# Compressed interaction layers and a DLRM top MLP over gathered embeddings

A Trainium2 kernel in raw Bass, and a series of changes to it. Each change is traced through the code, then its result is given.

Pool gathers embedding rows, the sync queue lays them out through DRAM scratch, and ten blocks pass through three interaction layers in the step order of BEGUN. For each step the factor rows are put into a ring of three two-bank PSUM slots in `factor`, by Tensor spreads or Scalar puts. The Vector engine and, from SBUF, Pool multiply them with the field tiles, the Tensor engine contracts the products into `acc`, and the Scalar engine applies relu and relays the result for the next layer. The first 128 samples run their top MLP early, in the ring slot of TOP_FACTOR, through the seven TOP_ITEMS. Per-engine programs (VECTOR, TENSOR, SCALAR) are computed from the constants, LOADS is itself a constant, and counting semaphores such as `vz_ready`, `vz_used`, `early_ps` and `early_done` order the engines.

## The inputs

The reference program's inputs, by name, type and shape:

~~~text
dense_ctx: float32 [512, 16]
ids: int32 [512, 32]
tbl_0: float32 [1250, 16]
tbl_1: float32 [1250, 16]
tbl_2: float32 [1250, 16]
tbl_3: float32 [125000, 16]
tbl_4: float32 [1000, 16]
tbl_5: float32 [125000, 16]
tbl_6: float32 [1000, 16]
tbl_7: float32 [1000, 16]
tbl_8: float32 [1250, 16]
tbl_9: float32 [1000, 16]
tbl_10: float32 [1000, 16]
tbl_11: float32 [125000, 16]
tbl_12: float32 [12500, 16]
tbl_13: float32 [125000, 16]
tbl_14: float32 [1000, 16]
tbl_15: float32 [1000, 16]
tbl_16: float32 [12500, 16]
tbl_17: float32 [1250, 16]
tbl_18: float32 [1250, 16]
tbl_19: float32 [1250, 16]
tbl_20: float32 [1000, 16]
tbl_21: float32 [12500, 16]
tbl_22: float32 [12500, 16]
tbl_23: float32 [1250, 16]
tbl_24: float32 [125000, 16]
tbl_25: float32 [12500, 16]
tbl_26: float32 [125000, 16]
tbl_27: float32 [1250, 16]
tbl_28: float32 [1250, 16]
tbl_29: float32 [12500, 16]
tbl_30: float32 [1250, 16]
tbl_31: float32 [1250, 16]
W_top1: float32 [208, 512]
b_top1: float32 [512]
W_top2: float32 [512, 256]
b_top2: float32 [256]
W_top3: float32 [256, 1]
L0_rec_W0: float32 [32, 32, 64]
L0_rec_W1: float32 [32, 64, 64]
L0_rec_W2: float32 [32, 64, 64]
~~~

## The kernel

This version passes the check below. Parts that the changes do not touch are left out, as marked.

~~~python
from contextlib import ExitStack
import concourse.bass as bass
from concourse import mybir
F32 = mybir.dt.float32
I32 = mybir.dt.int32
ALU = mybir.AluOpType
ACT = mybir.ActivationFunctionType
AX_X = mybir.AxisListType.X
P = 128
BATCH, FIELDS, DIM, HID = 512, 32, 16, 64
CHUNK = 32
N = CHUNK * DIM
PAIR = 2 * N
PAIRS = BATCH // (2 * CHUNK)
STREAMS = 2
MREP = 4
HROWS = P // MREP
TILES = FIELDS // MREP
HHALF = HID // HROWS
L0TILES = FIELDS // 2 // MREP
QUART = 4
GATHERS = 2 * CHUNK // QUART
F_TOP1, F_TOP2 = 512, 256
TOP_LOADS = 11 * 16
NARROW_PAIRS = 2
EARLY_PAIRS = 2
EARLY = 2 * EARLY_PAIRS * CHUNK
LATE_HALF = (PAIRS - EARLY_PAIRS) * CHUNK
LATE = 2 * LATE_HALF
BLOCKS = [(pair, half * N, N, half * GATHERS // 2, GATHERS // 2) for pair in range(NARROW_PAIRS) for half in range(2)]
BLOCKS += [(pair, 0, PAIR, 0, GATHERS) for pair in range(NARROW_PAIRS, PAIRS)]
LAST = len(BLOCKS) - 1
HALVES = [b for b, block in enumerate(BLOCKS) if block[2] == N]
def stream(b):
    return BLOCKS[b][0] % STREAMS
def by_field(b):
    return int(BLOCKS[b][0] >= NARROW_PAIRS)
def scratch_copies(b):
    return 1 if b in DIRECT or by_field(b) else 2
def blocks_before(b):
    return [a for a in range(b) if BLOCKS[a][0] == BLOCKS[b][0] - STREAMS]
def turn(b):
    return sum(1 for a in range(b) if stream(a) == stream(b))
BEGUN = [(0, 0), (1, 0), (0, 1), (2, 0), (0, 2), (1, 1), (0, 3), (1, 2), (2, 1), (2, 2), (1, 3), (0, 4), (0, 5),
    (2, 3), (1, 4), (1, 5), (2, 4), (0, 6), (2, 5), (0, 7), (1, 6), (1, 7), (0, 8), (2, 6), (2, 7), (0, 9), (1,
    8), (1, 9), (2, 8), (2, 9)]
INSIDE = {}
TOP_STEP = (2, 4)
TOP_AT = (-4, -4, -3, -3, -1, 0, 2)
TOP_ITEMS = [("top1", m) for m in range(F_TOP1 // P)] + [("top2", m) for m in range(F_TOP2 // P)] + [("y", 0)]
TOP_FACTOR = (("top", 0), 0)
DIRECT = (0,)
BURST = (1, 2, 3)
SPREAD = [(1, 0), (2, 3), (1, 4), (1, 5), (1, 9)]
HALF = [(2, 0), (1, 2), (2, 2), (1, 3), (2, 4), (1, 7), (2, 7)]
POOL_TILES = {(1, 0): 0, (2, 0): 0, (1, 1): 1, (2, 1): 0, (1, 2): 0, (2, 2): 0, (1, 3): 0, (2, 3): 3, (1, 4): 1,
    (1, 5): 5, (2, 4): 3, (2, 5): 4, (1, 6): 4, (1, 7): 3, (2, 6): 4, (2, 7): 5, (1, 8): 6, (1, 9): 4, (2, 8): 3,
    (2, 9): 6}
FIRST_GATHERS = 21
GATHERS_IN = {(0, 1): (2,), (0, 2): (11,), (1, 1): (1,), (0, 3): (7,), (0, 4): (24,), (0, 5): (15,), (2, 3): (2,
    0, 1), (1, 4): (2,), (1, 5): (10, 0, 0, 2, 0), (2, 4): (3, 0, 0), (0, 6): (2,), (2, 5): (7, 0, 0, 0), (1, 6):
    (0, 1, 0, 2), (1, 7): (3, 4, 0), (0, 8): (8,)}
PACED = {12: 1, 13: 2, 14: 4, 17: 5, 18: 6, 19: 7, 20: 8, 22: 9, 24: 11, 25: 14, 26: 15, 28: 16, 29: 17, 30: 18,
    31: 19, 33: 20, 36: 24, 37: 25, 38: 26, 39: 27, 40: 28, 43: 30, 44: 31, 45: 32, 46: 33, 47: 34, 48: 36, 49:
    37, 51: 38, 53: 40, 54: 41, 56: 43, 57: 44, 59: 45, 60: 46, 61: 47, 62: 48, 63: 49, 64: 51, 67: 53, 68: 54,
    69: 55, 70: 57, 71: 58, 73: 59, 74: 60, 75: 61, 78: 62, 79: 63, 82: 64, 85: 69, 87: 71, 88: 72, 91: 73, 93:
    74, 97: 78, 99: 80, 102: 83, 104: 84, 106: 85, 107: 86, 109: 87, 112: 96, 114: 97, 117: 99, 119: 100, 121:
    102, 122: 103, 125: 104, 126: 105, 127: 106}
BEHIND_SPREAD = {10: 1, 11: 3, 15: 4, 24: 5, 26: 6, 36: 7, 43: 8, 45: 9, 55: 10, 61: 11, 80: 12, 85: 13, 93: 14}
AFTER_ROW = (8,)
PAIRED = [(2, 0), (1, 1), (1, 2), (2, 1), (2, 2), (1, 3), (2, 3)]
TURN_LEAD, TURN_STEP = 4, 1
SPLIT = {8: (3, 3, 2), 7: (3, 2, 2), 6: (3, 3), 5: (3, 2), 4: (2, 2), 3: (3,), 2: (2,)}
SPLIT_LAST = {8: (3, 2, 2, 1), 7: (3, 2, 1, 1), 6: (2, 2, 1, 1), 5: (2, 2, 1), 4: (2, 1, 1), 3: (2, 1), 2: (1, 1)}
VTILES = 9
WARMING = 0
PRING = 4
FRING = 3
RRING = 3
GRING = 4
IN_FLIGHT = 3
IN_FLIGHT_DIRECT = 3
LOADS = [('scratch', 0), ('fields', 0), ('scratch', 1), ('operands', 1), ('fields', 1), ('scratch', 2),
    ('operands', 2), ('scratch', 3), ('operands', 3), ('fields', 2), ('scratch', 4), ('operands', 4), ('fields',
    3), ('scratch', 5), ('operands', 5), ('fields', 4), ('fields', 5), ('weights', 0), ('early', 0), ('scratch', 6), ('operands', 6),
    ('scratch', 7), ('operands', 7), ('fields', 6), ('fields', 7), ('scratch', 8), ('operands', 8), ('scratch',
    9), ('operands', 9), ('fields', 8), ('fields', 9)]
OWN, ACROSS = -1, L0TILES
DIRECT_FACTORS = [(OWN, 0), (1, 2), (3, ACROSS)]
def fields_order(b):
    return range(TILES) if not POOL_TILES[(1, b)] else [0, 1, 6, 2, 3, 7, 4, 5]
def first_factor(step):
    held = {0: lambda b: len(DIRECT_FACTORS) if b in DIRECT else HHALF if b in BURST else 1}
    return sum(held.get(layer, lambda b: HHALF)(b) for layer, b in BEGUN[:BEGUN.index(step)])
def apart(step):
    return step[0] == 0 and step[1] in BURST and first_factor(step) % FRING == FRING - 1
def vector_units(step):
    layer, b = step
    if layer == 0:
        if b in DIRECT:
            return [(0, 0, 1), (0, 1, 2), (0, 3, 1), (0, L0TILES, 1)]
        if apart(step):
            return [(0, t, 1) for t in range(L0TILES)]
        return [(0, 0, 2), (0, 2, 2)]
    units = [(0, t, 2) for t in range(0, TILES, 2)] if b in HALVES else [(0, 0, 3), (0, 3, 3), (0, 6, 2)]
    t = 0
    for nt in (SPLIT if step != BEGUN[-1] else SPLIT_LAST)[TILES - POOL_TILES[step]]:
        units.append((1, t, nt))
        t += nt
    assert t == TILES - POOL_TILES[step]
    return units
def pool_units(step):
    layer, b = step
    if layer == 0:
        return [(0, L0TILES)] if b not in DIRECT else []
    return [(1, t) for t in range(TILES - POOL_TILES[step], TILES)]
def tensor_units(step):
    v, p = len(vector_units(step)), len(pool_units(step))
    if step[0] == 0:
        return [("v", u) for u in range(v)] + [("p", u) for u in range(p)]
# ... lines 121 to 130 left out
def vector_program():
    program = []
    for step in BEGUN:
        mine = [(step, u) for u in range(len(vector_units(step)))]
        if step in INSIDE:
            at = next(i for i, (outer, u) in enumerate(program)
                      if outer == BEGUN[BEGUN.index(step) - 1] and u == INSIDE[step])
            program[at:at] = mine
        else:
            program += mine
    return program
def tensor_program():
    program = []
    for step in BEGUN:
        mine = [(step, who, u) for who, u in tensor_units(step)]
        if step in INSIDE:
            at = program.index((BEGUN[BEGUN.index(step) - 1], "v", INSIDE[step]))
            program[at:at] = mine
        else:
            program += mine
    for step, g in FACTORS:
        if (step in SPREAD or step in HALF or burst(step)) and g == 1:
            continue
        if step in SPREAD or step in HALF or spread_from_gathered(step) or burst(step):
            turns = range(L0TILES) if burst(step) else [L0TILES - 1]
            for t in turns:
                after = turn_after(step, t) if burst(step) else spread_after(step, g)
                made = VECTOR[after - 1]
                at = program.index((made[0], "v", made[1])) + 1 if after else 0
                while program[at][1] in ("spread", "wave", "turn"):
                    at += 1
                program.insert(at, (step, "turn", t) if t < L0TILES - 1 else (step, "spread", g))
            if spread_from_gathered(step):
                program.insert(at - 1 if step == BEGUN[0] and g == 1 else at, (step, "wave", g))
    for n, (what, m) in enumerate(TOP_ITEMS):
        made = VECTOR[top_after(n) - 1]
        at = program.index((made[0], "v", made[1])) + 1
        while program[at][1] in ("spread", "top1", "top2"):
            at += 1
        program.insert(at, (TOP_FACTOR[0], what, m))
    for step in PAIRED:
        at = max(i for i, item in enumerate(program) if item[0] == step and item[1] in ("v", "p")) + 2
        program.insert(at, (step, "join", 0))
    return program
VECTOR = vector_program()
def vectors_to(step):
    return max(i for i, (of, _) in enumerate(VECTOR) if of == step) + 1
def source(step):
    return step[0] - 1, step[1]
def spread_from_gathered(step):
    return step[0] == 0 and step[1] in DIRECT
def burst(step):
    return step[0] == 0 and step[1] in BURST
def factor_entries(step, u):
    g, t, _ = vector_units(step)[u]
    if burst(step):
        return [(step, 0), (step, 1)]
    if spread_from_gathered(step):
        g = next(e for e, held in enumerate(DIRECT_FACTORS) if t in held)
    return [(step, g)]
FACTORS = list(dict.fromkeys(entry for step, u in VECTOR for entry in factor_entries(step, u)))
FACTORS.insert(FACTORS.index((TOP_STEP, 0)), TOP_FACTOR)
def top_after(n):
    return VECTOR.index((TOP_STEP, 0)) + TOP_AT[n]
FACTOR_USED = [top_after(len(TOP_ITEMS) - 1) + 1 if entry == TOP_FACTOR else max(i for i, (step, u) in enumerate(VECTOR)
                   if entry in factor_entries(step, u)) + 1
               for entry in FACTORS]
def factor_free(entry):
    e = FACTORS.index(entry)
    wide = [FACTOR_USED[f] for f in range(e) if FACTORS[f][0] != entry[0] and apart(FACTORS[f][0])]
    return max(wide + [FACTOR_USED[e - FRING] if e >= FRING else 0])
def behind_top(entry):
    return FACTORS.index(entry) - FRING == FACTORS.index(TOP_FACTOR)
def spread_free(step):
    return max(factor_free((step, g)) for g in range(HHALF))
def turn_after(step, t):
    return max(spread_free(step), VECTOR.index((step, 0)) - TURN_LEAD + t * TURN_STEP)
def spread_after(step, g):
    if spread_from_gathered(step):
        return max(factor_free((step, g)), max(0, VECTOR.index((step, 0)) - 2))
    if step in HALF:
        return max(factor_free((step, 0)), min(vectors_to(source(step)) + 1, VECTOR.index((step, 0))))
    return max(spread_free(step), min(vectors_to(source(step)) + 1, VECTOR.index((step, 0))))
TENSOR = tensor_program()
ORDER = sorted(BEGUN, key=lambda step: max(i for i, (of, who, u) in enumerate(TENSOR) if of == step and who != "join"))
POOLS = [(step, u) for step in BEGUN for u in range(len(pool_units(step)))]
POOLS_USED = [(step, u) for step, who, u in TENSOR if who == "p"]
assert VECTOR == [(step, u) for step, who, u in TENSOR if who == "v"]
assert sorted(POOLS) == sorted(POOLS_USED)
def pools_to(step):
    return max([i + 1 for i, (of, _) in enumerate(POOLS) if of == step], default=0)
def pools_used_to(step):
    return max([i + 1 for i, (of, _) in enumerate(POOLS_USED) if of == step], default=0)
SPREADS = [(step, g) for step, who, g in TENSOR if who == "spread"]
JOINED = [step for step, who, g in TENSOR if who == "join"]
WAVES = [(step, g) for step, who, g in TENSOR if who == "wave"]
COPIED = [step for step in BEGUN if step in SPREAD and pool_units(step)]
def places():
    at, out = 0, []
    for step, u in VECTOR:
        nt = vector_units(step)[u][2]
        if at + nt > VTILES:
            at = 0
        over = [j for j, (first, tiles, _) in enumerate(out) if first < at + nt and at < first + tiles]
        out.append((at, nt, over[-1] + 1 if over else 0))
        at += nt
    return out
PLACES = places()
PLANE = [entry for entry in POOLS if entry[0][0]]
PRODUCT_USED = [POOLS_USED.index(entry) + 1 for entry in PLANE]
COLUMNS = [0]
for _step, _u in VECTOR:
    COLUMNS.append(COLUMNS[-1] + vector_units(_step)[_u][2] * BLOCKS[_step[1]][2])
def sum_places():
    places, due = {}, list(ORDER)
    for i in range(len(VECTOR)):
        while due and vectors_to(due[0]) <= i + 1 and COLUMNS[i + 1] - COLUMNS[vectors_to(due[0])] >= 6 * PAIR:
            places.setdefault(i, []).append(due.pop(0))
    return places, due
SUMS_AFTER, SUMS_LAST = sum_places()
TOP_LAG = PAIR
RELU_LAG, JOIN_LAG, SPREAD_LAG, RELAY_LAG, OWN_LEAD = PAIR, PAIR, PAIR, 9 * PAIR, 2 * PAIR
def scalar_program():
    due = []
    for step in BEGUN:
        if step in PAIRED:
            due.append((COLUMNS[vectors_to(step)] + RELU_LAG, "fold", step, 0))
        due.append((COLUMNS[vectors_to(step)] + (JOIN_LAG if step in PAIRED else 0) + RELU_LAG, "relu", step, 0))
        for g in range(HHALF if step[0] else 0 if burst(step) else 1):
            free = COLUMNS[factor_free((step, g))]
            if spread_from_gathered(step):
                due.append((COLUMNS[spread_after(step, 0)], "own", step, 0))
            elif step in SPREAD:
                if step in COPIED and g == 1:
                    due.append((COLUMNS[spread_after(step, g)] + SPREAD_LAG, "copy", step, g))
            elif step[0]:
                if step not in HALF or g == 1:
                    due.append((max(free, COLUMNS[vectors_to(source(step))] + RELAY_LAG), "put", step, g))
            else:
                first = COLUMNS[VECTOR.index((step, 0))]
                due.append((max(free, first - OWN_LEAD), "put", step, g))
    relus = [item for item in due if item[1] in ("fold", "relu")]
    puts, late = sorted((item for item in due if item not in relus), key=lambda item: FACTORS.index(item[2:])), 0
    for k, (at, *work) in enumerate(puts):
        late = max(late, at)
        puts[k] = (late, *work)
    tops = [(COLUMNS[top_after(n)] + TOP_LAG, what, TOP_FACTOR[0], m) for n, (what, m) in enumerate(TOP_ITEMS)]
    due = tops + relus + puts
    return [work for _, *work in sorted(due, key=lambda item: item[0])]
SCALAR = scalar_program()
PUT = [(step, g) for what, step, g in SCALAR if what == "put"]
assert [step for what, step, g in SCALAR if what == "relu"] == ORDER
assert [step for what, step, g in SCALAR if what == "copy"] == COPIED
def cin_dlrm(nc, table, ids, first_row, unit, pairs, turned, across, w0a, w0b, w0c, w1, w2, wt1, bt1, wt2,
             bt2, wt3, wt1_dense, dense, out):
    with ExitStack() as ctx:
        def sb(name, shape, dt=F32):
            return ctx.enter_context(nc.sbuf_tensor(name, shape, dt))
        def ps(name, shape):
            return ctx.enter_context(nc.psum_tensor(name, shape, F32))
        def sem(name):
            return ctx.enter_context(nc.semaphore(name))
        fields_dram = [nc.dram_tensor(f"fields{b}", (2 * FIELDS, block[2]), F32).ap()
                       for b, block in enumerate(BLOCKS)]
        ids_sb = sb("ids_sb", [P, PAIRS * GATHERS], I32)
        first_sb = sb("first_sb", [P, 2], I32)
        index = sb("index", [P, PAIRS * GATHERS], I32)
        gathered = sb("gathered", [P, GRING, GATHERS, DIM])
        own = [sb(f"own{s}", [P, PAIR]) for s in range(STREAMS)]
        rotated = sb("rotated", [P, L0TILES, PAIR])
        opposite = [sb(f"opposite{s}", [P, PAIR // QUART]) for s in range(STREAMS)]
        fields = [sb(f"fields_sb{s}", [P, TILES, PAIR]) for s in range(STREAMS)]
        hidden = [sb(f"hidden{s}", [P, HHALF, PAIR]) for s in range(STREAMS)]
        relu_out = [sb(f"relu_out{n}", [P, N]) for n in range(RRING)]
        vz = sb("vz", [P, VTILES, PAIR])
# ... lines 306 to 340 left out
        index_ready = sem("index_ready")
        rows_in = [sem(f"rows_in{b}") for b in range(len(BLOCKS))]
        scratch_in = [[sem(f"scratch_in{b}_{c}") for c in range(scratch_copies(b))] for b in range(len(BLOCKS))]
        own_in = [sem(f"own_in{s}") for s in range(STREAMS)]
        rotated_in = [sem(f"rotated_in{t}") for t in range(L0TILES)]
# ... lines 346 to 355 left out
        relu_done, sums_done = sem("relu_done"), sem("sums_done")
        relayed = {(step, g): sem(f"relayed{step[0]}_{step[1]}_{g}") for step in BEGUN
                   if step[0] and step not in SPREAD for g in range(HHALF) if g or step not in HALF}
        top1_wave, top1_ps = sem("top1_wave"), sem("top1_ps")
        top1_done = [sem(f"top1_done{m}") for m in range(F_TOP1 // P)]
        top2_ps, top2_done = sem("top2_ps"), [[sem(f"top2_done{m}_{h}") for h in range(2)] for m in range(2)]
        early_in, early_ps, early_done = sem("early_in"), sem("early_ps"), sem("early_done")
        y_ps, y_done, out_done = sem("y_ps"), sem("y_done"), sem("out_done")
        def factor_of(step, g):
            half = BLOCKS[step[1]][2] // 2
            return factor[FACTORS.index((step, g)) % FRING][:, :, 0:half]
        def acc_of(step, ab):
            return acc[ab * HID:(ab + 1) * HID, ORDER.index(step) % 2, 0:BLOCKS[step[1]][2] // 2]
        def relu_of(step):
            return relu_out[ORDER.index(step) % RRING][:, 0:BLOCKS[step[1]][2] // 2]
        def hidden_of(step, g):
            _, col, cols, _, _ = BLOCKS[step[1]]
            return hidden[stream(step[1])][:, g, col:col + cols]
        def slot_of(step, held):
            g = next(e for e, of in enumerate(DIRECT_FACTORS) if held in of)
            half = BLOCKS[step[1]][2] // 2
            at = DIRECT_FACTORS[g].index(held) * half
            return factor[FACTORS.index((step, g)) % FRING][:, :, at:at + half]
        def burst_banks(step):
            a, b = (FACTORS.index((step, g)) % FRING for g in range(2))
            return factors[:, 2 * a:2 * a + 4, :] if b == a + 1 else factors[:, :, :]
        def burst_bank(step, q):
            return factors[:, 2 * sorted(FACTORS.index((step, g)) % FRING for g in range(2))[q // 2] + q % 2, :]
        def quarter_rows(b):
            pair, _, _, first, rows = BLOCKS[b]
            return gathered[:, pair % GRING, first:first + rows, :].rearrange("p b d -> p (b d)")
        def rotated_count(b):
            return 16 * sum(1 for a in range(b + 1) if a not in DIRECT + BURST)
        def operands_in(b):
            return 16 * sum(1 for a in range(b + 1) if a not in DIRECT and stream(a) == stream(b))
        def landed(b):
            return 16 * (turn(b) + 1)
        def second_half(b):
            return b not in DIRECT and b - 1 not in DIRECT and BLOCKS[b - 1][0] == BLOCKS[b][0]
        def relayed_halves(step):
            return [1] if step in HALF else range(HHALF)
        def pools_read(step):
            return max([pools_to(of) for of in BEGUN[:BEGUN.index(step)]
                        if of[0] and pool_units(of) and stream(of[1]) == stream(step[1])], default=0)
        def half_batch(h):
            return slice(h * LATE_HALF, (h + 1) * LATE_HALF)
        def top1_bank(m):
            return factor[m // 2][:, m % 2, 0:LATE]
        def top2_bank(m, h):
            return acc[:, 1, half_batch(0)] if (m, h) == (1, 1) else factor[2][:, m, half_batch(h)]
        def early_bank(n):
            return factor[FACTORS.index(TOP_FACTOR) % FRING][:, n, :]
        block = ctx.enter_context(nc.Block())
        @block.sync
        def _(sp):
# ... lines 411 to 423 left out
            sp.dma_start(bt2_sb[:, :], bt2).then_inc(top_in, 16)
            def scratch(b):
                pair, _, _, first, rows = BLOCKS[b]
                sp.wait_ge(rows_in[b], 16 * rows)
# ... lines 428 to 473 left out
            def field_tiles(b):
# ... lines 475 to 483 left out
                for k, t in enumerate(order):
# ... lines 485 to 488 left out
                    if k >= flying:
                        sp.wait_ge(fields_in[s][order[k - flying]], landed(b))
                    sp.dma_start(fields[s][:, t, col:col + cols], each).then_inc(fields_in[s][t], 16)
            def top_weights():
                sp.dma_start(wt1_sb, wt1[0:2 * HID, :]).then_inc(top_in, 16)
                for ab in range(2):
                    sp.dma_start(wt1c_sb[ab * HID:(ab + 1) * HID, :], wt1[2 * HID:3 * HID, :]).then_inc(top_in, 16)
                sp.dma_start(dense_sb, dense[:, EARLY:]).then_inc(top_in, 16)
                sp.dma_start(wt1e_sb[:, :], wt1[2 * HID:, :]).then_inc(top_in, 16)
                sp.dma_start(early2[HID:HID + DIM, :], dense[0:DIM, 0:EARLY]).then_inc(top_in, 16)
                sp.dma_start(wt1_dense_sb, wt1_dense).then_inc(top_in, 16)
                sp.dma_start(wt2_sb, wt2.rearrange("(m p) n -> p m n", p=P)).then_inc(top_in, 16)
            def early_sums():
                last = max(b for b, block in enumerate(BLOCKS) if block[0] < EARLY_PAIRS)
                for layer in range(3):
                    sp.wait_ge(sums_done, max(ORDER.index((layer, b)) for b in range(last + 1)) + 1)
                    to, first = (early2, 0) if layer == 2 else (early01, layer * HID)
                    for ab in range(2):
                        sp.dma_start(to[first:first + HID, ab * (EARLY // 2):(ab + 1) * (EARLY // 2)],
                                     feats[layer][ab * HID:(ab + 1) * HID, 0:EARLY_PAIRS, :]
                                     .rearrange("p c j -> p (c j)")).then_inc(early_in, 16)
            for what, b in LOADS:
# ... lines 511 to 518 left out
                else:
                    field_tiles(b)
            sp.wait_ge(early_done, len(TOP_ITEMS))
            sp.dma_start(out[0:EARLY, :].rearrange("(c a j) o -> o a c j", a=2, j=CHUNK),
                         early_y[:, :].rearrange("o (a c j) -> o a c j", a=2, j=CHUNK)).then_inc(out_done, 16)
# ... lines 524 to 534 left out
        def _(pool):
            def rows_landed(i):
                pair, j = divmod(i, GATHERS)
                b, first = next((b, first) for b, (of, _, _, first, rows) in enumerate(BLOCKS)
                                if of == pair and first <= j < first + rows)
                pool.wait_ge(rows_in[b], 16 * (j - first + 1))
            def gather(i):
# ... lines 542 to 561 left out
                if i in PACED:
                    pool.wait_ge(vz_used, PACED[i])
                if i in BEHIND_SPREAD:
                    pool.wait_ge(factor_spread, BEHIND_SPREAD[i])
                if i == NARROW_PAIRS * GATHERS:
                    pool.wait_ge(index_ready, 2)
# ... lines 568 to 570 left out
            def opposite_product(step):
                _, col, cols, _, _ = BLOCKS[step[1]]
                s, quarter, at = stream(step[1]), cols // QUART, col // QUART
                pool.wait_ge(opposite_in[s], operands_in(step[1]))
                if step[1] - 1 not in DIRECT:
                    pool.wait_ge(pz_used, pools_used_to((0, step[1] - 1)))
                nc.gpsimd.tensor_tensor(oz[:, 0:quarter], quarter_rows(step[1]),
                                        opposite[s][:, at:at + quarter],
                                        ALU.mult).then_inc(pz_ready, 1)
# ... lines 580 to 616 left out
        def _(dve):
# ... lines 618 to 688 left out
            def dim_sums(step):
                layer, b = step
                pair, col, cols, _, _ = BLOCKS[b]
                first, count = col // DIM // 2, cols // DIM // 2
                dve.wait_ge(relu_done, ORDER.index(step) + 1)
                nc.vector.tensor_reduce(feats[layer][:, pair, first:first + count],
                                        relu_of(step).rearrange("p (b d) -> p b d", d=DIM),
                                        op=ALU.add, axis=AX_X).then_inc(sums_done, 1)
            for i in range(len(VECTOR)):
                product(i)
                for done in SUMS_AFTER.get(i, []):
# ... lines 700 to 703 left out
            for m in range(1, F_TOP1 // P, 2):
                dve.wait_ge(top1_ps, m + 1)
                nc.vector.tensor_scalar(top1[:, m, 0:LATE], top1_bank(m), bt1_sb[:, m:m + 1], 0.0,
                                        op0=ALU.add, op1=ALU.max).then_inc(top1_done[m], 1)
            dve.wait_ge(top2_ps, 3)
            nc.vector.tensor_scalar(top2[:, 1, half_batch(1)], top2_bank(1, 1), bt2_sb[:, 1:2], 0.0,
                                    op0=ALU.add, op1=ALU.max).then_inc(top2_done[1][1], 1)
            dve.wait_ge(y_ps, 1)
            nc.vector.tensor_copy(y_sb, acc[:, 0, 0:LATE_HALF // 2]).then_inc(y_done, 1)
        @block.scalar
        def _(act):
            def put_factor(step, g):
                _, col, cols, _, _ = BLOCKS[step[1]]
                s = stream(step[1])
                if factor_free((step, g)):
                    act.wait_ge(vz_ready, factor_free((step, g)))
                if behind_top((step, g)):
                    act.wait_ge(early_done, len(TOP_ITEMS))
                if step[0] == 0:
                    act.wait_ge(own_in[s], operands_in(step[1]))
                    src = own[s][:, col:col + cols]
                else:
                    act.wait_ge(relayed[step, g], 32)
                    src = hidden_of(step, g)
                nc.scalar.activation(factor_of(step, g), src.rearrange("p (a n) -> p a n", a=2),
                                     ACT.Copy).then_inc(factor_put, 1)
            def copy_own(step):
                _, col, cols, _, _ = BLOCKS[step[1]]
                act.wait_ge(factor_spread, SPREADS.index((step, 0)) + 1)
                nc.scalar.activation(own[stream(step[1])][:, col:col + cols].rearrange("p (a n) -> p a n", a=2),
                                     slot_of(step, OWN), ACT.Copy).then_inc(own_copied, 1)
            def copy_hidden(step, g):
                act.wait_ge(factor_spread, SPREADS.index((step, 0)) + 1)
                if pools_read(step):
                    act.wait_ge(pz_ready, pools_read(step))
                nc.scalar.activation(hidden_of(step, g).rearrange("p (a n) -> p a n", a=2), factor_of(step, g),
                                     ACT.Copy).then_inc(hidden_copied, 1)
            def contracted(step):
                act.wait_ge(vz_used, vectors_to(step))
                if pool_units(step):
                    act.wait_ge(pz_used, pools_used_to(step))
            def fold(step):
                j = JOINED.index(step)
                contracted(step)
                if j:
                    act.wait_ge(joined, j)
                nc.scalar.activation(folds[:, :], acc[:, ORDER.index(step) % 2, :], ACT.Copy).then_inc(folded, 1)
            def relu(step):
                n = ORDER.index(step)
                if step in PAIRED:
                    act.wait_ge(joined, JOINED.index(step) + 1)
                else:
                    contracted(step)
                if n >= RRING:
                    layer, b = before = ORDER[n - RRING]
                    act.wait_ge(sums_done, n - RRING + 1)
                    if (layer + 1, b) in SPREAD or (layer + 1, b) in HALF:
                        act.wait_ge(factor_spread, SPREADS.index(((layer + 1, b), 0)) + 1)
                    if layer < 2 and (layer + 1, b) not in SPREAD:
                        for g in relayed_halves((layer + 1, b)):
                            act.wait_ge(relayed[(layer + 1, b), g], 32)
                half = BLOCKS[step[1]][2] // 2
                nc.scalar.activation(relu_of(step), acc[:, n % 2, 0:half], ACT.Relu).then_inc(relu_done, 1)
            def relay(step):
                _, col, cols, _, _ = BLOCKS[step[1]]
                s = stream(step[1])
                act.wait_ge(relu_done, ORDER.index(step) + 1)
                if pools_read((step[0] + 1, step[1])):
                    act.wait_ge(pz_ready, pools_read((step[0] + 1, step[1])))
                for g in relayed_halves((step[0] + 1, step[1])):
                    for ab in range(2):
                        row, at = ab * HID + g * HROWS, col + ab * cols // 2
                        act.dma_start(hidden[s][:, g, at:at + cols // 2],
                                      relu_of(step)[row:row + HROWS, None, :]
                                      .broadcast_to([HROWS, MREP, cols // 2])).then_inc(relayed[(step[0] + 1, step[1]), g], 16)
            def early_top(what, m):
                act.wait_ge(early_ps, max(n for n, item in enumerate(TOP_ITEMS) if item[0] == what) + 1)
                if what == "top1":
                    nc.scalar.activation(early_top1[:, m, :], early_bank(0)[:, m * EARLY:(m + 1) * EARLY],
                                         ACT.Relu, bias=bt1_sb[:, m:m + 1]).then_inc(early_done, 1)
                elif what == "top2":
                    nc.scalar.activation(early_top2[:, m, :], early_bank(1)[:, m * EARLY:(m + 1) * EARLY],
                                         ACT.Relu, bias=bt2_sb[:, m:m + 1]).then_inc(early_done, 1)
                else:
                    nc.scalar.activation(early_y[:, :], early_bank(1)[0:1, 2 * EARLY:3 * EARLY],
                                         ACT.Copy).then_inc(early_done, 1)
            for what, step, g in SCALAR:
                if what in ("top1", "top2", "y"):
                    early_top(what, g)
                elif what == "put":
                    put_factor(step, g)
                elif what == "own":
                    copy_own(step)
                elif what == "copy":
                    copy_hidden(step, g)
                elif what == "fold":
                    fold(step)
                else:
                    relu(step)
                    if step[0] < 2 and (step[0] + 1, step[1]) not in SPREAD:
                        relay(step)
            act.wait_ge(top_in, TOP_LOADS)
            for m in range(0, F_TOP1 // P, 2):
                act.wait_ge(top1_ps, m + 2)
                nc.scalar.activation(top1[:, m, 0:LATE], top1_bank(m),
                                     ACT.Relu, bias=bt1_sb[:, m:m + 1]).then_inc(top1_done[m], 1)
            for m, h in ((0, 0), (0, 1), (1, 0)):
                act.wait_ge(top2_ps, m + 1)
                nc.scalar.activation(top2[:, m, half_batch(h)], top2_bank(m, h),
                                     ACT.Relu, bias=bt2_sb[:, m:m + 1]).then_inc(top2_done[m][h], 1)
        @block.tensor
        def _(pe):
            def spread(step):
                before = source(step)
                pe.wait_ge(relu_done, ORDER.index(before) + 1)
                if any(behind_top((step, g)) for g in range(1 if step in HALF else HHALF)):
                    pe.wait_ge(early_done, len(TOP_ITEMS))
                free = factor_free((step, 0)) if step in HALF else spread_free(step)
                if free:
                    pe.wait_ge(vz_ready, free)
                for g in range(1 if step in HALF else HHALF):
                    for ab in range(2):
                        row = ab * HID + g * HROWS
# ... lines 827 to 864 left out
            def contract(step, who, u, start, stop):
# ... lines 866 to 870 left out
                if who == "v":
                    g, t, nt = vector_units(step)[u]
                    i = VECTOR.index((step, u))
                    pe.wait_ge(vz_ready, i + 1)
                    at = PLACES[i][0]
# ... lines 876 to 882 left out
                if layer == 0 and t == L0TILES:
                    pieces = []
                    for q in (0, 2, 1, 3):
                        part = slice(q % 2 * quarter, (q % 2 + 1) * quarter)
                        last = nc.tensor.matmul(acc_of(step, q // 2)[:, part], w0c_sb[:, by_field(b), q, :], quarters,
                                                start=False, stop=q % 2 == 1)
                for j, (kt, z) in enumerate(pieces):
                    if step in PAIRED:
                        side = tiles_of(step).index(kt)
# ... lines 892 to 900 left out
            def tiles_of(step):
                out = []
                for of, who, u in TENSOR:
                    if of == step and who == "v":
                        g, t, nt = vector_units(step)[u]
                        out += [g * TILES + t + j for j in range(nt)]
                    elif of == step and who == "p":
                        g, t = pool_units(step)[u]
                        out.append(g * TILES + t)
                return out
            def join(step):
                half = BLOCKS[step[1]][2] // 2
                pe.wait_ge(folded, JOINED.index(step) + 1)
                for ab in range(2):
                    last = nc.tensor.matmul(acc_of(step, ab), pairs_sb[:, :], folds[:, ab * half:(ab + 1) * half],
                                            start=True, stop=True)
                last.then_inc(joined, 1)
            def early_top(what, m):
                if what == "top1":
                    if m == 0:
                        pe.wait_ge(top_in, TOP_LOADS)
                        pe.wait_ge(early_in, 96)
                        pe.wait_ge(vz_ready, factor_free(TOP_FACTOR))
                    to = early_bank(0)[:, m * EARLY:(m + 1) * EARLY]
                    nc.tensor.matmul(to, wt1_sb[:, m * P:(m + 1) * P], early01[:, :], start=True, stop=False)
                    last = nc.tensor.matmul(to, wt1e_sb[:, m * P:(m + 1) * P], early2[:, :], start=False, stop=True)
                elif what == "top2":
                    to = early_bank(1)[:, m * EARLY:(m + 1) * EARLY]
                    for k in range(F_TOP1 // P):
                        if m == 0:
                            pe.wait_ge(early_done, k + 1)
                        last = nc.tensor.matmul(to, wt2_sb[:, k, m * P:(m + 1) * P], early_top1[:, k, :],
                                                start=k == 0, stop=k == F_TOP1 // P - 1)
                else:
                    for k in range(F_TOP2 // P):
                        if k == 0:
                            pe.wait_ge(early_done, len(TOP_ITEMS) - 1)
                        last = nc.tensor.matmul(early_bank(1)[0:1, 2 * EARLY:3 * EARLY], wt3_sb[:, k:k + 1],
                                                early_top2[:, k, :], start=k == 0, stop=k == F_TOP2 // P - 1)
                last.then_inc(early_ps, 1)
            def top1_first(m):
                nc.tensor.matmul(top1_bank(m), wt1_sb[:, m * P:(m + 1) * P], stack01, start=False, stop=False)
            def top2_part(m, h, k):
                to, rows = (factor[2][:, 0, 0:LATE], top1[:, k, 0:LATE]) if m == 0 else (top2_bank(1, h), top1[:, k, half_batch(h)])
                return nc.tensor.matmul(to, wt2_sb[:, k, m * P:(m + 1) * P], rows,
                                        start=k == 0, stop=k == F_TOP1 // P - 1)
            def top1_half(m, ab):
                row = slice(ab * HID, (ab + 1) * HID)
                sums = feats[2][row, EARLY_PAIRS:, :].rearrange("p c j -> p (c j)")
                return nc.tensor.matmul(top1_bank(m)[:, half_batch(ab)], wt1c_sb[row, m * P:(m + 1) * P], sums,
                                        start=False, stop=(m + ab) % 2 == 1)
# ... lines 952 to 974 left out
            pe.wait_ge(stack01_in, 64)
            pe.wait_ge(vz_ready, len(VECTOR))
            for m in range(F_TOP1 // P):
                row = slice(m * HROWS, (m + 1) * HROWS)
                nc.tensor.matmul(top1_bank(m), wt1_dense_sb[row, :], dense_sb[row, :], start=True, stop=False)
            top1_first(0)
            top1_first(1)
            pe.wait_ge(sums_done, len(ORDER))
            for ab in range(2):
                top1_half(ab, ab).then_inc(top1_wave, 1)
# ... lines 985 to 1017 left out
def kernel(**inputs):
# ... lines 1019 to 1031 left out
    first_row = np.stack([np.tile(first.astype(np.int32), QUART), np.repeat(first.astype(np.int32), QUART)], axis=1)
# ... lines 1033 to 1052 left out
    def upper(w):
        w = np.asarray(w).reshape(TILES, MREP, HHALF, HROWS, HID).transpose(3, 1, 2, 0, 4)
        return np.ascontiguousarray(w.reshape(P, HHALF * TILES, HID))
    def columns(v, tiles):
        return np.ascontiguousarray(np.asarray(v).reshape(tiles, P).T)
# ... lines 1058 to 1063 left out
    arrays = {
        "table": table, "ids": ids, "first_row": first_row, "unit": unit.reshape(P, P),
        "pairs": np.tile(np.eye(HID, dtype=np.float32), (2, 1)),
# ... lines 1067 to 1077 left out
    args = [nc.dram_tensor(k, v.shape, mybir.dt.from_np(v.dtype), kind="ExternalInput").ap()
            for k, v in arrays.items()]
    out = nc.dram_tensor("out_y", (BATCH, 1), F32, kind="ExternalOutput").ap()
# ... lines 1081 to 1084 left out
~~~

## The check

Each version is built for the chip and then run in the instruction-level simulator with its race detector on. The run must end, and the outputs must be finite and agree with the reference within bounds. A version can fail by a data race (a PSUM bank conflict among them), a semaphore race, a deadlock, NaN or inf, wrong values, a read of memory that it has not written, or a refusal by the build. The simulator fills memory that was never written with NaN and refuses most reads of bytes that still belong to an earlier tile.

## Change 1, to the kernel above

~~~diff
--- before.py
+++ after.py
@@ -192,7 +192,7 @@
 FACTORS.insert(FACTORS.index((TOP_STEP, 0)), TOP_FACTOR)
 def top_after(n):
     return VECTOR.index((TOP_STEP, 0)) + TOP_AT[n]
-FACTOR_USED = [top_after(len(TOP_ITEMS) - 1) + 1 if entry == TOP_FACTOR else max(i for i, (step, u) in enumerate(VECTOR)
+FACTOR_USED = [VECTOR.index((TOP_STEP, 0)) if entry == TOP_FACTOR else max(i for i, (step, u) in enumerate(VECTOR)
                    if entry in factor_entries(step, u)) + 1
                for entry in FACTORS]
 def factor_free(entry):
~~~

The change sets the FACTOR_USED entry of TOP_FACTOR to the index of TOP_STEP's first Vector unit, instead of one past the position of the "y" item. Two things are to be checked: whether the `early_done` wait under behind_top alone keeps the slot's next writer behind every early_bank access, and whether SCALAR and TENSOR still place the "y" item before any work that waits for it.

VECTOR.index((TOP_STEP, 0)) is 81 and "y" has `top_after` 83, so the entry for TOP_FACTOR falls from 84 to 81. TOP_FACTOR is index 31; only index 34, the factor of (0, 6), takes its slot next. That put waits for `vz_ready` 81 and, under behind_top, for `early_done` 7. The slot's older occupant, half 1 of (1, 4) at index 28, is used up at 77. The seventh `early_done` comes from the "y" activation, which waited for `early_ps` 7, so all seven matmul groups and all seven reads are over. The put therefore follows every early_bank access.

In SCALAR the put is due at max(COLUMNS[81], COLUMNS[86] - OWN_LEAD). Unit 85 has two tiles of 1024, so this is COLUMNS[85], which also exceeded the old COLUMNS[84]. "y" is due at COLUMNS[83] + PAIR, less than COLUMNS[84], and stays ahead. In TENSOR "y" stands behind unit 82, while the put is first needed at unit 86. (0, 6) is neither SPREAD, HALF nor burst, so no spread waits on it. No wait closes on itself.

Verdict: it passes the check.

Result: the version passed the check.

## Change 2, to the kernel above

~~~diff
--- before.py
+++ after.py
@@ -82,7 +82,7 @@
 IN_FLIGHT_DIRECT = 3
 LOADS = [('scratch', 0), ('fields', 0), ('scratch', 1), ('operands', 1), ('fields', 1), ('scratch', 2),
     ('operands', 2), ('scratch', 3), ('operands', 3), ('fields', 2), ('scratch', 4), ('operands', 4), ('fields',
-    3), ('scratch', 5), ('operands', 5), ('fields', 4), ('fields', 5), ('weights', 0), ('early', 0), ('scratch', 6), ('operands', 6),
+    3), ('scratch', 5), ('operands', 5), ('fields', 4), ('fields', 5), ('weights', 0), ('scratch', 6), ('operands', 6), ('early', 0),
     ('scratch', 7), ('operands', 7), ('fields', 6), ('fields', 7), ('scratch', 8), ('operands', 8), ('scratch',
     9), ('operands', 9), ('fields', 8), ('fields', 9)]
 OWN, ACROSS = -1, L0TILES
~~~

The change moves the ('early', 0) entry of LOADS behind the scratch and operands entries of block 6, so early_sums is issued later on the sync queue. Two things are to be checked: whether `rows_in[6]` can reach its count from gathers that need no Tensor work behind early_top's wait on `early_in`, and whether the operands buffers of block 6 come free without such work.

Block 6 is pair 4, so `sp.wait_ge(rows_in[b], 16 * rows)` needs 256 from gathers 64 to 79. Their PACED counts run from 51 to 63 of `vz_used`, and the BEHIND_SPREAD key nearest below is 61, asking for 11 spreads; the eleventh, of (1, 3), stands behind unit 46. GATHERS_IN places these gathers in the shares of (0, 4) and (0, 5), whose Vector units are 61 to 64. The first early item has `top_after` 77: the Tensor engine contracts units 0 to 76 before it waits for `early_in` 96. So `rows_in[6]` fills from work in front of that wait.

Block 6 is on stream 0, as is block 4. `own[0]` was read by the put of (0, 4) and `opposite[0]` by its opposite_product; `rotated`, which has no stream index, last served block 5 at units 63 and 64. All of this precedes unit 76, and none of it awaits `early_done` or `early_ps`. The operands buffers come free, early_sums is issued, and `early_in` reaches its six increments of 16 while the Tensor engine waits behind unit 76.

Verdict: it passes the check.

Result: the version passed the check.

## Change 3, to the kernel above

~~~diff
--- before.py
+++ after.py
@@ -275,7 +275,7 @@
         late = max(late, at)
         puts[k] = (late, *work)
     tops = [(COLUMNS[top_after(n)] + TOP_LAG, what, TOP_FACTOR[0], m) for n, (what, m) in enumerate(TOP_ITEMS)]
-    due = tops + relus + puts
+    due = relus + puts + tops
     return [work for _, *work in sorted(due, key=lambda item: item[0])]
 SCALAR = scalar_program()
 PUT = [(step, g) for what, step, g in SCALAR if what == "put"]
~~~

The change puts the early top items last in the list that scalar_program sorts stably, so at equal columns they follow relu, fold and put work. Two things are to be checked: whether the waits of each relu now ahead of an early_top item can be met by Tensor work not behind that item's `early_done`, and whether the put that behind_top guards follows the "y" item in SCALAR.

Counting from COLUMNS[77] in units of PAIR, the early items are due at 1, 1, 4, 4, 9, 12 and 18. The relu of (1, 4) is due at 1 and that of (1, 5) at 12, so only these two, with their relays, move ahead: one before top1 0, the other before top2 1.

The relu of (1, 4) waits for `vz_used` 77 and its Pool tile. Every product of (1, 4) stands in TENSOR before those of (1, 5), and the first Tensor wait on `early_done` is top2 0, behind unit 79. The relu of (1, 5) waits for all products of (1, 5), which end before those of (2, 4) begin. The next `early_done` wait that needs top2 1 is the 6 of "y", behind unit 82 in (2, 4). The counts 1 to 4 that top2 0 needs come from top1 activations due at 1 and 4, ahead of that relu. Their other waits are for (0, 4) and (0, 5), three places back in ORDER, whose sums and next spreads stand before unit 77. Neither relu waits on work behind its item.

The guarded put of (0, 6) is due at COLUMNS[85], which is 22, against 18 for "y". The columns differ, so stable order does not matter, and "y" stays first.

Verdict: it passes the check.

Result: the version passed the check.
